# A change to a kernel

A Trainium2 kernel in raw Bass for eight cores. Each change is traced through the code before it is run; then its result is given, and at the end why.

## The inputs

From the reference program:

~~~python
kernel_name = 'mk_prb_d1_jaxref_1024_361a39'
def setup_inputs(seed: int = 0):
    np.random.seed(seed)
    _w = jnp.asarray
    def _L0_attn_setup():
        import jax, jax.numpy as jnp
        import numpy as np
        D_MODEL = 1024
        D_STATE = 128
        BATCH = 8
        SEQ = 4096
        key = jax.random.key(seed)
        ks = jax.random.split(key, 10)
        s = 0.1
        return {'x': jax.random.normal(ks[0], (BATCH, SEQ, D_MODEL), dtype=jnp.float32), 'Wi': jax.random.normal(ks[1], (D_STATE, D_MODEL), dtype=jnp.float32) * 0.02, 'bi': jnp.zeros((D_STATE,), dtype=jnp.float32), 'Ws': jax.random.normal(ks[2], (D_STATE, D_MODEL), dtype=jnp.float32) * 0.02, 'bs': jnp.zeros((D_STATE,), dtype=jnp.float32), 'Wo': jax.random.normal(ks[3], (D_MODEL, D_STATE), dtype=jnp.float32) * 0.02, 'bo': jnp.zeros((D_MODEL,), dtype=jnp.float32), 'A': jax.random.normal(ks[4], (D_STATE, D_STATE), dtype=jnp.float32) * s, 'B': jax.random.normal(ks[5], (D_STATE, D_STATE), dtype=jnp.float32) * s, 'C': jax.random.normal(ks[6], (D_STATE, D_STATE), dtype=jnp.float32) * s}
    _L0_attn_in = _L0_attn_setup()
    def _L0_ffn_setup():
        import jax, jax.numpy as jnp
        import numpy as np
        B, S, H, E, I, K = (2, 2048, 1024, 8, 1024, 2)
        ALPHA, LIMIT = (1.702, 7.0)
        key = jax.random.key(seed)
        ks = jax.random.split(key, 5)
        sc = 0.02
        return {'hidden_states': jax.random.normal(ks[0], (B, S, H), jnp.float32), 'router_weight': jax.random.normal(ks[1], (H, E), jnp.float32) * sc, 'gate_up_proj': jax.random.normal(ks[2], (E, H, 2 * I), jnp.float32) * sc, 'gate_up_proj_bias': jnp.zeros((E, 2 * I), jnp.float32), 'down_proj': jax.random.normal(ks[3], (E, I, H), jnp.float32) * sc, 'down_proj_bias': jnp.zeros((E, H), jnp.float32)}
    _L0_ffn_in = _L0_ffn_setup()
    _d = {
        "L0_attn_x": _L0_attn_in["x"],
        "L0_attn_Wi": _L0_attn_in["Wi"],
        "L0_attn_bi": _L0_attn_in["bi"],
        "L0_attn_Ws": _L0_attn_in["Ws"],
        "L0_attn_bs": _L0_attn_in["bs"],
        "L0_attn_Wo": _L0_attn_in["Wo"],
        "L0_attn_bo": _L0_attn_in["bo"],
        "L0_attn_A": _L0_attn_in["A"],
        "L0_attn_B": _L0_attn_in["B"],
        "L0_attn_C": _L0_attn_in["C"],
        "L0_ffn_router_weight": _L0_ffn_in["router_weight"],
        "L0_ffn_gate_up_proj": _L0_ffn_in["gate_up_proj"],
        "L0_ffn_gate_up_proj_bias": _L0_ffn_in["gate_up_proj_bias"],
        "L0_ffn_down_proj": _L0_ffn_in["down_proj"],
        "L0_ffn_down_proj_bias": _L0_ffn_in["down_proj_bias"],
    }
    _x0 = _d["L0_attn_x"]
    _d["L0_attn_x"] = jax.random.normal(jax.random.fold_in(jax.random.key(seed), 1), (2, 8192, 1024), dtype=_x0.dtype)
    del _x0
    return _d
~~~

## The kernel

This version passes the check below. Parts that the changes do not touch are left out, as marked.

~~~python
import numpy as np
import concourse.bass as bass
import concourse.mybir as mybir
from contextlib import ExitStack
from concourse.bass_utils import run_bass_kernel_spmd
F32 = mybir.dt.float32
BF16 = mybir.dt.bfloat16
I32 = mybir.dt.int32
U32 = mybir.dt.uint32
AX = mybir.AxisListType.X
ALU = mybir.AluOpType
ACT = mybir.ActivationFunctionType
DM = 1024
NTOK = 2048
W = 128
LCH = 32
NCH = NTOK // LCH
WCH = 96
WOFF = W - WCH
NSTEP = WCH + LCH
TW = W + NTOK
NDC = DM // 128
NT = NTOK // 128
# ... lines 24 to 28 left out
NB = 39
GR = 3
NG = NB // GR
NR = 3
GUS = 2 * NI * NDC
GH = GUS // 2
# ... lines 35 to 44 stand in the diff
        self.engine = engine
        self.values = {}
    def inc(self, ins, sem):
        self.values[sem.name] = self.values.get(sem.name, 0) + 1
        ins.then_inc(sem, 1)
        return sem, self.values[sem.name]
    def after(self, mark):
        self.engine.wait_ge(mark[0], mark[1])
def build_nc():
    nc = bass.Bass("TRN2", target_bir_lowering=False)
    def din(name, shape):
        return nc.dram_tensor(name, shape, F32, kind="ExternalInput").ap()
    d_xm = din("xm", [NTOK, DM])
    d_xw = din("xw", [W, DM])
    d_dmask = din("dmask", [128, 1])
    d_eye = din("eye", [128, 128])
    d_AT = din("AT", [128, 128])
    d_BT = din("BT", [128, 128])
    d_CT = din("CT", [128, 128])
    d_WiT = din("WiT", [128, NDC, 128])
    d_WsT = din("WsT", [128, NDC, 128])
    d_WoT = din("WoT", [128, DM])
    d_Wr = din("Wr", [128, NDC, 8])
    d_bi = din("bi", [128, 1])
    d_bs = din("bs", [128, 1])
# ... lines 70 to 81 stand in the diff
    wgu_at = -(-nc.sbuf_base // 32) * 32
    wd_at = wgu_at + 2 * NR * GUS
    with ExitStack() as es:
        def sb(name, shape, dt):
            return es.enter_context(nc.sbuf_tensor(name, shape, dt))
        def ps(name, shape, dt):
            return es.enter_context(nc.psum_tensor(name, shape, dt))
        def sem(name):
            return es.enter_context(nc.semaphore(name))
        wgu = sb("wgu", [128, NR * GUS], BF16)
        wd = sb("wd", [128, NR * DNS], BF16)
        xg = sb("xg", [128, GR, DM], BF16)
        mix = sb("mix", [128, 13 * 512], BF16)
        actT = sb("actT", [128, GR, DM], BF16)
        zbuf = sb("zbuf", [128, 3, DM], BF16)
        SPb = sb("SPb", [128, 1 + TW], BF16)
        Dt = sb("Dt", [128, TW + LCH], BF16)
        G = sb("G", [128, NTOK], BF16)
# ... lines 100 to 104 left out
        sI16 = sb("sI16", [128, 128], BF16)
        sI32 = sb("sI32", [128, 128], F32)
        sWoT = sb("sWoT", [128, DM], BF16)
        sWr = sb("sWr", [128, NDC, 8], BF16)
        sbi = sb("sbi", [128, 1], F32)
        sbs = sb("sbs", [128, 1], F32)
        brow = sb("brow", [56, 2 * NI], BF16)
        sdm = sb("sdm", [128, 1], F32)
# ... lines 113 to 119 stand in the diff
        epst = sb("epst", [128, 1], F32)
        ohm = sb("ohm", [128, NT, 8], BF16)
# ... lines 122 to 128 stand in the diff
        lx0 = sb("lx0", [128, NG, NR], U32)
        lx1 = sb("lx1", [128, NG, NR], U32)
        lxd = sb("lxd", [128, NG, NR], U32)
        pgu = [ps("pg0", [128, 512], F32), ps("pu0", [128, 512], F32),
               ps("pg1", [128, 512], F32), ps("pu1", [128, 512], F32)]
        py = [ps("py0", [128, 512], F32), ps("py1", [128, 512], F32)]
        ptr = ps("ptr", [128, 1024], BF16)
        pch = ps("pch", [128, 512], F32)
# ... lines 137 to 141 left out
        tmpi = wd[:, 2 * DNS + TW:3 * DNS].bitcast(I32)
        def tm(lo, shape, of=tmp):
            n = 1
            for k in shape:
                n *= k
            names = "abc"[:len(shape)]
            flat = of[:, lo:lo + n]
            if len(shape) == 1:
                return flat
            return flat.rearrange("p (%s) -> p %s" % (" ".join(names), " ".join(names)),
                                  **{x: k for x, k in zip(names, shape)})
        r8 = [tm(128 * i, [NT, 8]) for i in range(3)]
        oh = tm(384, [2, NT, 8])
        smask = tm(640, [8, NT])
        m12 = tm(768, [4, NT])
        wk = tm(832, [2, NT])
        slot = tm(864, [2, NT])
        slotp = tm(896, [2, NT])
        sloti = tm(928, [2, NT], tmpi)
# ... lines 161 to 166 stand in the diff
        gexp = tm(2144, [NG, 9])
        gev = tm(2272, [NG, 9])
        lis = tm(2400, [NG, NR])
        bsrc = tm(2144, [136])
        brest = tm(2304, [136])
# ... lines 172 to 174 left out
        xT = mix[:, 3584:3584 + GR * DM].rearrange("p (i f) -> p i f", f=DM)
        ohp = mix[:, 0:4096].rearrange("p (k t f) -> p k t f", k=2, f=128)
        eqb = mix[:, 4096:4096 + 32 * NB].rearrange("p (i b) -> p i b", b=NB)
        rmap = wgu[:, GUS:GUS + 32 * NB * 4].rearrange("p (i b v) -> p i b v", b=NB, v=4)
        sWiT = actT[:, 0].rearrange("p (d f) -> p d f", f=128)
        sWsT = actT[:, 1].rearrange("p (d f) -> p d f", f=128)
        sdbo = brow[0:11, 0:DM]
        sgub = brow[32:56, :]
        ys_bf = SPb[:, 0:NTOK]
        w11 = Dt[0:11, 0:NTOK]
        pxt = [ptr[:], py[1][:].bitcast(BF16)]
        plog = pgu[3][:, 0:128].rearrange("p (t e) -> p t e", e=8)
        prank = py[0][:, 0:128].rearrange("p (t e) -> p t e", e=8)
        ptot = py[0][:, 128:256].rearrange("p (t e) -> p t e", e=8)
        pmap = pgu[2][:, 0:NB * 4].rearrange("p (b v) -> p b v", v=4)
        def XN(t):
            return xg[:, 0] if t == NT else wgu[:, t * DM:(t + 1) * DM]
        def XR(t):
            at = (t // 4) * GUS + (t % 4) * 2 * DM if t < 12 else GH + (t - 12) * 2 * DM
            return wgu[:, at:at + 2 * DM].bitcast(F32)
# ... lines 195 to 200 stand in the diff
        s_wr = sem("s_wr")
        s_proj = sem("s_proj")
        s_const = sem("s_const")
        s_late = sem("s_late")
        s_x = [sem("s_x%d" % i) for i in range(NT + 1)]
# ... lines 206 to 216 left out
        s_z = [sem("s_z%d" % i) for i in range(3)]
        s_zr = [sem("s_zr%d" % i) for i in range(8)]
        s_y = sem("s_y")
# ... lines 220 to 225 left out
        s_map = sem("s_map")
        s_gu = sem("s_gu")
        s_ta = sem("s_ta")
        s_dn = sem("s_dn")
        s_tx = sem("s_tx")
# ... lines 231 to 236 stand in the diff
        s_u = sem("s_u")
        s_sp = sem("s_sp")
        s_sigw = sem("s_sigw")
        s_ae = sem("s_ae")
        s_sig = sem("s_sig")
        s_yev = sem("s_yev")
        s_step = sem("s_step")
        s_w11 = sem("s_w11")
        s_ys = sem("s_ys")
        s_v = sem("s_v")
# ... lines 247 to 254 left out
        s_idx = sem("s_idx")
        s_tab = sem("s_tab")
        s_lx = sem("s_lx")
        s_wtm = sem("s_wtm")
        s_gate = sem("s_gate")
        s_up = sem("s_up")
        s_tw = sem("s_tw")
# ... lines 262 to 267 stand in the diff
        XND = 16 * NT // 2
# ... lines 269 to 275 stand in the diff
            for dst, src in [(sWiT, d_WiT), (sWsT, d_WsT), (sbi[:], d_bi), (sbs[:], d_bs)]:
                g.dma_start(dst, src).then_inc(s_proj, 16)
            for dst, src in [(sAT[:], d_AT), (sBT[:], d_BT), (sCT[:], d_CT), (sdm[:], d_dmask),
                             (stri[:], d_tri), (rc[:], d_rc), (sI32[:], d_eye)]:
                g.dma_start(dst, src).then_inc(s_const, 16)
            g.wait_ge(s_x[NT], 16)
            g.dma_start(wd[:, 0:DNS], d_Wd[0:128, :]).then_inc(s_wd, 16)
            g.dma_start(sWoT[:], d_WoT).then_inc(s_late, 16)
            g.dma_start(brow[0:8, 0:DM], d_dbr).then_inc(s_late, 16)
            g.wait_ge(s_xnd[0], XND)
            g.wait_ge(s_xt, NT // 2)
            g.dma_start(wgu[:, 0:GH], d_W0[0:128, :]).then_inc(s_w0, 16)
            g.wait_ge(s_xnd[1], XND)
            g.wait_ge(s_xt, NT)
# ... lines 290 to 296 stand in the diff
                g.indirect_dma_start(out=xg[:, j % GR], out_offset=None, in_=d_xn,
                                     in_offset=bass.IndirectOffsetOnAxis(ap=gidx[:, j:j + 1], axis=0),
                                     bounds_check=last_token, oob_is_err=True).then_inc(s_xg[j % GR], 16)
            def load(dst, src, index, k, arrived):
                for place in range(1 if k == 0 else 0, NR):
                    g.indirect_dma_start(out=dst(place), out_offset=None, in_=src,
                                         in_offset=bass.IndirectOffsetOnAxis(ap=index[:, k, place:place + 1], axis=0),
                                         bounds_check=last_weight, oob_is_err=False).then_inc(arrived, 16)
            def load0(k):
# ... lines 306 to 308 left out
                else:
                    g.wait_ge(s_gu, 6 * k - 3)
                load(lambda p: wgu[:, p * GUS:p * GUS + GH], d_W0, lx0, k, s_l0)
            def load1(k):
                if k > 0:
                    g.wait_ge(s_gu, 6 * k)
# ... lines 315 to 321 left out
                load(lambda p: wd[:, p * DNS:(p + 1) * DNS], d_Wd, lxd, k, s_ld)
            gather(0)
            load0(0)
            gather(1)
# ... lines 326 to 347 stand in the diff
            for t in range(NT):
                s.dma_start(X(t), d_xm[t * 128:(t + 1) * 128, :]).then_inc(s_x[t], 16)
            s.dma_start(X(NT), d_xw[:, :]).then_inc(s_x[NT], 16)
            s.wait_ge(s_split, 3)
            for k in range(3):
                s.dma_start(d_gub[k], bpart[:, k, 0:128]).then_inc(s_bout, 16)
                s.dma_start(d_bo[k], bpart[:, k, 128:136]).then_inc(s_bout, 16)
# ... lines 355 to 377 stand in the diff
            def load_offset(name, table, top):
                reg = t.alloc_register(name)
                t.reg_load(reg, table)
                return reg, t.snap(reg, donate=True, min_val=0, max_val=2 * top,
                                   guaranteed_mod_val=0, out_of_modulus=1024)
            def ring_matmul(out, lhs, tile, at, value, o, start, stop):
                rhs = tile[:, bass.ds((value + 2 * o) // 2, 512)]
                ins = t.matmul(out, lhs, rhs, start=start, stop=stop, skip_group_check=True)
                t.free_register(lowered.lower(rhs.offset * 2 + at))
                return ins
            def x_transposes(tc):
# ... lines 389 to 393 left out
                for dc in range(NDC):
                    ins = t.transpose(pxt[tc % 2][:, dc * 128:(dc + 1) * 128],
                                      XN(tc)[:, dc * 128:(dc + 1) * 128], sI16[:])
                ins.then_inc(s_xt, 1)
            def logits(tc):
# ... lines 399 to 401 left out
                for dc in range(NDC):
                    ins = t.matmul(plog[:, tc, :], xfm[:, tc % 8, dc, :], sWr[:, dc, :],
                                   start=(dc == 0), stop=(dc == NDC - 1), skip_group_check=True)
                ins.then_inc(s_log, 1)
            def u_and_sp(q):
# ... lines 407 to 414 left out
                for dc in range(NDC):
                    ins = t.matmul(pgu[0][:, 0:n], sWiT[:, dc, :], xfm[:, c0:c0 + nt, dc, :],
                                   start=(dc == 0), stop=(dc == NDC - 1))
# ... lines 418 to 420 left out
                for dc in range(NDC):
                    ins = t.matmul(pgu[1][:, 0:n], sWsT[:, dc, :], xfm[:, c0:c0 + nt, dc, :],
                                   start=(dc == 0), stop=(dc == NDC - 1))
                ins.then_inc(s_ms, 1)
            def D_rows(q):
                n = 512 if q < 4 else 128
                c0 = W + 512 * q if q < 4 else 0
                bank = pgu[2 - 2 * (q % 2)]
# ... lines 429 to 433 left out
                elif q >= 2:
                    t.wait_ge(s_D, q - 1)
                t.matmul(bank[:, 0:n], sAT[:], SPb[:, c0:c0 + n],
                         start=True, stop=False, skip_group_check=True)
                t.matmul(bank[:, 0:n], sBT[:], u_bf[:, c0:c0 + n],
                         start=False, stop=True, skip_group_check=True).then_inc(s_md, 1)
# ... lines 440 to 449 left out
            def chain(n):
                if n == 0:
                    t.wait_ge(s_D, 5)
                else:
                    t.wait_ge(s_step, n)
                if n % 8 == 0:
                    b0 = WOFF + n
                    inj = Dt[:, b0:b0 + NTOK].rearrange("p (c l) -> p l c", l=LCH)[:, 0:8, :]
                    t.matmul(pch[:].rearrange("p (l c) -> p l c", c=NCH), sI16[:], inj,
                             start=True, stop=False, skip_group_check=True)
                if n == 0:
                    rhs = gz[:]
                elif n <= WCH:
                    rhs = gw[:, ((n - 1) % 2) * NCH:((n - 1) % 2) * NCH + NCH]
                else:
                    rhs = G[:, n - 1 - WCH:NTOK:LCH]
                t.matmul(pch[:, (n % 8) * NCH:(n % 8 + 1) * NCH], sAT[:], rhs,
                         start=False, stop=True, skip_group_check=True).then_inc(s_mstep, 1)
            for n in range(PRE[0]):
                chain(n)
            t.wait_ge(s_cnt, 1)
            t.matmul(py[0][:, 128:256], ones[:], ohm[:].rearrange("p t e -> p (t e)"),
                     start=True, stop=True, skip_group_check=True)
            t.matmul(py[0][:, 0:128], stri[:, 0], ohm[:].rearrange("p t e -> p (t e)"),
                     start=True, stop=True, skip_group_check=True).then_inc(s_rank, 1)
            for n in range(PRE[0], PRE[0] + PRE[1]):
                chain(n)
            for i in range(2 * NT):
                if i % NT == 0:
                    t.wait_ge(s_ohp, 2 + 2 * (i // NT))
                ins = t.matmul(pgu[2][:, 0:NB * 4], ohp[:, i // NT, i % NT, :],
# ... lines 481 to 483 left out
            def bank_free(k, turn):
                if turn > 0 and TURNS[turn - 1] >= 6 and k == NG - 1:
# ... lines 486 to 488 left out
                elif TURNS[turn - 1] < 6:
# ... lines 490 to 492 left out
            def x_group(k, i):
# ... lines 494 to 496 left out
                elif i == 0:
# ... lines 498 to 500 left out
                for q in range(NDC):
                    ins = t.transpose(ptr[:, q * 128:(q + 1) * 128], xg[:, i, q * 128:(q + 1) * 128], sI16[:])
                ins.then_inc(s_tx, 1)
            def act_group(k, u):
                bank_free(k, TURNS.index(u))
                t.wait_ge(s_act, 6 * k + u + 1)
                for q in range(4):
# ... lines 508 to 519 stand in the diff
                    else:
# ... lines 521 to 528 stand in the diff
                    else:
                        t.wait_ge(s_w11, q)
# ... lines 531 to 554 stand in the diff
                h, i = divmod(u, GR)
                j = GR * k + i
                n = 6 * k + u
                if i == 0:
# ... lines 559 to 567 left out
                pg, pu = pgu[2 * (n % 2)], pgu[2 * (n % 2) + 1]
                oe = ohe[32:56, j:j + 1].to_broadcast([24, 128])
                t.matmul(pg[:], oe, sgub[:, h * 512:(h + 1) * 512],
                         start=True, stop=False, skip_group_check=True)
                t.matmul(pu[:], oe, sgub[:, NI + h * 512:NI + (h + 1) * 512],
                         start=True, stop=False, skip_group_check=True)
                for dc in range(NDC):
                    o = h * GH + dc * 1024
                    lhs = xT[:, i, dc * 128:(dc + 1) * 128]
                    ring_matmul(pg[:], lhs, wgu, wgu_at, at, o, False, dc == NDC - 1)
                    ins = ring_matmul(pu[:], lhs, wgu, wgu_at, at, o + 512, False, dc == NDC - 1)
# ... lines 579 to 587 stand in the diff
                unit = 6 + i
                if i == 0:
                    if k == 0:
                        t.wait_ge(s_wd, 16)
                    t.wait_ge(s_ld, 16 * (2 + NR * k))
                reg, at = load_offset("dn%d" % j, rgt[0:1, 1, j:j + 1], (NR - 1) * DNS)
                for n in range(2):
                    if j > 0:
                        t.wait_ge(s_yev, 2 * j - 1 + n)
                    for ic in range(NDC):
                        if n == 0 and ic % 4 == 0:
                            t.wait_ge(s_ae, 6 * k + i + 1 + 3 * (ic // 4))
                        ins = ring_matmul(py[n][:], actT[:, i, ic * 128:(ic + 1) * 128], wd, wd_at, at,
# ... lines 601 to 608 stand in the diff
                        x_group(k + 1, i)
                t.free_register(reg)
            for n in range(PRE[0] + PRE[1], NPRE):
                chain(n)
            t.wait_ge(s_tab, 3)
            t.wait_ge(s_bias, 32)
            for i in range(GR):
                x_group(0, i)
            for k in range(NG):
                for u in range(6):
# ... lines 619 to 624 stand in the diff
        def _(v):
            c = Count(v)
            v.memset(gz[:], 0.0).then_inc(s_init, 1)
            v.memset(epst[:], EPS).then_inc(s_init, 1)
# ... lines 629 to 636 left out
            def moments(tc):
                b = tc % 2
                v.wait_ge(s_x[tc], 16)
# ... lines 640 to 645 left out
            def normalize(tc):
# ... lines 647 to 650 left out
                c.inc(v.tensor_scalar(XN(tc), X(tc), mv[:, b, 0:1], sd[:, b, 1:2],
                                      ALU.subtract, ALU.mult), s_xn)
# ... lines 653 to 669 left out
            down8 = rc[:, 78:86].unsqueeze(1).to_broadcast([128, NT, 8])
            def bc8(a):
                return a.unsqueeze(2).to_broadcast([128, NT, 8])
            def one_hot(k, src, best):
                m = c.inc(v.reduce_max(m12[:, best], src, AX), s_v)
                c.after(m)
                m = c.inc(v.tensor_tensor(r8[1], src, bc8(m12[:, best]), ALU.is_equal), s_v)
# ... lines 677 to 681 left out
                return c.inc(v.tensor_tensor(oh[:, k], r8[2], bc8(m12[:, 2]), ALU.is_equal), s_v)
# ... lines 683 to 686 left out
            m = c.inc(v.scalar_tensor_tensor(r8[0], oh[:, 0], -1e30, plog, ALU.mult, ALU.add), s_v)
# ... lines 688 to 699 left out
            m = c.inc(v.tensor_tensor_scan(r8[0].rearrange("p t e -> p (t e)"),
                                           smask.rearrange("p e t -> p (e t)"),
                                           r8[1].rearrange("p t e -> p (t e)"), 0.0, ALU.mult, ALU.add), s_v)
            c.after(m)
            m = c.inc(v.tensor_tensor(cmpk, cum[:, :, NT - 1:NT].to_broadcast([128, 8, 15]),
                                      rc[:, 94:109].unsqueeze(1).to_broadcast([128, 8, 15]), ALU.is_gt), s_v)
# ... lines 706 to 709 left out
            m = c.inc(v.tensor_scalar(ex8[:, 1, 0:8], ex8[:, 0, 0:8], 1.0, None, ALU.add), s_v)
            c.after(m)
            m = c.inc(v.tensor_tensor_scan(ex8[:, 3, 0:8], rc[:, 86:94], ex8[:, 1, 0:8], 0.0,
                                           ALU.mult, ALU.add), s_v)
# ... lines 714 to 717 left out
            m = c.inc(v.scalar_tensor_tensor(r8[1], first.unsqueeze(1).to_broadcast([128, NT, 8]), 128.0,
                                             r8[2], ALU.mult, ALU.add), s_v)
# ... lines 720 to 722 left out
            m = c.inc(v.tensor_mul(r8[1], r8[0], oh[:, 0]), s_v)
            m2 = c.inc(v.tensor_mul(r8[2], r8[0], oh[:, 1]), s_v)
            c.after(m)
            c.inc(v.reduce_sum(slot[:, 0], r8[1], AX), s_v)
# ... lines 727 to 745 stand in the diff
            mw = c.inc(v.tensor_sub(vals[:, :, :, 3], wk, vals[:, :, :, 2]), s_v)
            c.after(m)
            slot32 = slot.rearrange("p k t -> p (k t)")
            m = c.inc(v.tensor_tensor(eqb, rc[:, 39:78].unsqueeze(1).to_broadcast([128, 32, NB]),
                                      slot32.unsqueeze(2).to_broadcast([128, 32, NB]), ALU.is_equal), s_v)
            c.after(m)
            c.after(mw)
            for k in range(2):
                c.inc(v.tensor_tensor(ohp[:, k], stri[:, 1].unsqueeze(1).to_broadcast([128, NT, 128]),
                                      slotp[:, k].unsqueeze(2).to_broadcast([128, NT, 128]),
                                      ALU.is_equal), s_ohp)
                sl = slice(k * NT, (k + 1) * NT)
                c.inc(v.tensor_mul(rmap[:, sl], eqb[:, sl].unsqueeze(3).to_broadcast([128, NT, NB, 4]),
                                   vals[:, k].unsqueeze(2).to_broadcast([128, NT, NB, 4])), s_ohp)
            iob = rc[:, 0:39]
            m = c.inc(v.tensor_tensor(ge[:, :, 0:8], iob.unsqueeze(2).to_broadcast([128, NB, 8]),
                                      first.unsqueeze(1).to_broadcast([128, NB, 8]), ALU.is_ge), s_v)
            c.after(m)
            m = c.inc(v.reduce_sum(fj[:, 0], ge[:, :, 0:8], AX), s_v)
            c.after(m)
            c.inc(v.tensor_scalar(ohe[32:56], fj[32:56, 0], rc[32:56, 160:161], None, ALU.is_equal), s_tab)
            def ring(dst, lo):
                m = c.inc(v.tensor_mul(li24, ge[:, :, 0:8],
                                       rc[:, lo:lo + 8].unsqueeze(1).to_broadcast([128, NB, 8])), s_v)
                c.after(m)
                m = c.inc(v.reduce_sum(fj[:, 1 + dst], li24, AX), s_v)
                c.after(m)
                return c.inc(v.tensor_copy(rgt[:, dst], fj[:, 1 + dst]), s_tab)
            m = ring(0, 109)
            c.after(m)
            ring(1, 117)
# ... lines 777 to 787 stand in the diff
            c.after(m2)
            c.inc(v.tensor_add(wtm[:, :, 0:8], r8[0], r8[1]), s_wtm)
            grp = ex8[:, 0, 0:8]
            old = ex8[:, 3, 0:8]
            many = tm(1664, [8, 13])
            m = c.inc(v.tensor_tensor(many, first.unsqueeze(2).to_broadcast([128, 8, 13]),
                                      rc[:, 135:148].unsqueeze(1).to_broadcast([128, 8, 13]), ALU.is_ge), s_v)
# ... lines 795 to 797 left out
            m = c.inc(v.tensor_tensor(many, ex8[:, 2, 0:8].unsqueeze(2).to_broadcast([128, 8, 13]),
                                      rc[:, 134:147].unsqueeze(1).to_broadcast([128, 8, 13]), ALU.is_gt), s_v)
# ... lines 800 to 802 left out
            def load_index(dst, due):
                m = c.inc(v.tensor_tensor(ex8[:, 1, 0:8], due, old, ALU.max), s_v)
                c.after(m)
                m = c.inc(v.tensor_tensor(gexp, rc[:, 0:NG].unsqueeze(2).to_broadcast([128, NG, 9]),
                                          ex8[:, 1, 0:9].unsqueeze(1).to_broadcast([128, NG, 9]),
                                          ALU.is_equal), s_v)
                c.after(m)
                m = c.inc(v.tensor_mul(gev, gexp, rc[:, 125:134].unsqueeze(1).to_broadcast([128, NG, 9])), s_v)
# ... lines 811 to 813 left out
                return c.inc(v.tensor_scalar(dst, lis, BIG, None, ALU.add), s_lx)
            m = load_index(lxd[:], grp)
            c.after(m)
            m = c.inc(v.tensor_tensor(grp, grp, rc[:, 148:156], ALU.subtract), s_v)
# ... lines 818 to 821 left out
            def xt_out(k, i):
                v.wait_ge(s_tx, GR * k + i + 1)
                c.inc(v.tensor_copy(xT[:, i], ptr[:]), s_xT)
            for i in range(GR):
                xt_out(0, i)
            def elementwise(n):
                gt, sg, ut = el_g[n % 2], el_s[n % 2], el_u[n % 3]
                v.wait_ge(s_gu, n + 1)
                if n >= 2:
                    v.wait_ge(s_act, n - 1)
                c.inc(v.tensor_scalar(gt, pgu[2 * (n % 2)][:], LIMIT, None, ALU.min), s_gate)
                if n >= 3:
                    v.wait_ge(s_ta, n - 2)
                mu = c.inc(v.tensor_scalar(ut, pgu[2 * (n % 2) + 1][:], LIMIT, -LIMIT, ALU.min, ALU.max), s_up)
                v.wait_ge(s_sig, n + 1)
                m = c.inc(v.tensor_mul(sg, gt, sg), s_tw)
# ... lines 838 to 861 stand in the diff
            c = Count(a)
            def std(tc):
                b = tc % 2
                a.wait_ge(s_var, tc + 1)
# ... lines 866 to 879 left out
            def u_and_sp(q):
# ... lines 881 to 883 left out
                c.inc(a.activation(u_bf[:, c0:c0 + n], pgu[0][:, 0:n], ACT.Identity, bias=sbi[:]), s_u)
                a.wait_ge(s_ms, q + 1)
                c.inc(a.activation(SPb[:, 1 + c0:1 + c0 + n], pgu[1][:, 0:n], ACT.Identity, bias=sbs[:]), s_sp)
# ... lines 887 to 896 left out
            for q in range(5):
                n = 512 if q < 4 else 128
                c0 = W + 512 * q if q < 4 else 0
                bank = pgu[2 - 2 * (q % 2)]
                a.wait_ge(s_md, q + 1)
                if q < 4:
                    c.inc(a.copy(Dt[:, c0:c0 + n], bank[:, 0:n]), s_D)
                else:
                    c.inc(a.activation(Dt[:, 0:n], bank[:, 0:n], ACT.Copy, scale=sdm[:, 0:1]), s_D)
            def chain(n):
                a.wait_ge(s_mstep, n + 1)
                if n < WCH:
                    dst = gw[:, (n % 2) * NCH:(n % 2) * NCH + NCH]
                else:
                    dst = G[:, n - WCH:NTOK:LCH]
                c.inc(a.activation(dst, pch[:, (n % 8) * NCH:(n % 8 + 1) * NCH], ACT.Tanh), s_step)
            for n in range(PRE[0]):
                chain(n)
            a.wait_ge(s_dw, 1)
# ... lines 916 to 931 stand in the diff
                i, h = u % GR, u // GR
                a.wait_ge(s_ta, 6 * k + u + 1)
                c.inc(a.copy(actT[:, i, h * 512:(h + 1) * 512], ptr[:, 0:512]), s_ae)
            def sigmoid(n):
                a.wait_ge(s_gate, n + 1)
                c.inc(a.activation(el_s[n % 2], el_g[n % 2], ACT.Sigmoid, scale=ALPHA), s_sig)
# ... lines 938 to 944 stand in the diff
                                   scale=wsl[:, b:b + 1]), s_yev)
            for k in range(NG):
                for u in range(6):
                    if u == 0 and k > 0:
# ... lines 949 to 970 stand in the diff
    rc[:, 78:86] = 8 - np.arange(8)
    rc[:, 86:94] = 1
    rc[:, 94:109] = 128 * np.arange(1, 16)
    g = np.array([e % NR for e in range(NEXP)]) * GUS * 2
    d = np.array([e % NR for e in range(NEXP)]) * DNS * 2
    rc[:, 109:117] = np.diff(g, prepend=0)
    rc[:, 117:125] = np.diff(d, prepend=0)
    for m in range(1, NEXP):
        rc[:, 125 + m] = m * 128 + p - BIG
    rc[:, 134:148] = GR * np.arange(14)
# ... lines 981 to 987 stand in the diff
                L0_ffn_router_weight, L0_ffn_gate_up_proj, L0_ffn_gate_up_proj_bias,
                L0_ffn_down_proj, L0_ffn_down_proj_bias):
    f = lambda a: np.ascontiguousarray(np.asarray(a), dtype=np.float32)
    x = f(L0_attn_x).reshape(16384, DM)
# ... lines 992 to 998 left out
    com["eye"] = np.eye(128, dtype=np.float32)
    com["AT"] = np.ascontiguousarray(A.T)
    com["BT"] = np.ascontiguousarray(B.T)
    com["CT"] = np.ascontiguousarray(C.T)
    com["WiT"] = np.ascontiguousarray(Wi.T.reshape(NDC, 128, 128).transpose(1, 0, 2))
    com["WsT"] = np.ascontiguousarray(Ws.T.reshape(NDC, 128, 128).transpose(1, 0, 2))
    com["WoT"] = np.ascontiguousarray(Wo.T)
    com["Wr"] = np.ascontiguousarray(Wr.reshape(NDC, 128, 8).transpose(1, 0, 2))
# ... lines 1007 to 1009 left out
    for h in range(2):
        com["W%d" % h] = np.ascontiguousarray(gu[:, :, :, :, h]).reshape(NEXP * 128, GUS // 2)
    com["Wd"] = np.ascontiguousarray(dwn.reshape(NEXP, NDC, 128, DM).transpose(0, 2, 1, 3)).reshape(NEXP * 128, DNS)
    gb = np.concatenate([gub[:, 0::2], gub[:, 1::2]], axis=1)
    com["bias"] = np.concatenate([gb.reshape(128, 128), bo.reshape(128, 8)], axis=1)
    com["dbr"] = np.ascontiguousarray(dwb)
    tri = np.zeros((128, 2, 128), np.float32)
    tri[:, 0] = np.triu(np.ones((128, 128), np.float32), 1)
    tri[:, 1] = np.arange(128)
    com["tri"] = tri
    com["consts"] = constants()
    in_maps = []
    for c in range(8):
        m = dict(com)
        r0 = c * NTOK
        m["xm"] = np.ascontiguousarray(x[r0:r0 + NTOK])
        if c % 4 == 0:
            m["xw"] = np.zeros((W, DM), np.float32)
            m["dmask"] = np.zeros((128, 1), np.float32)
        else:
            m["xw"] = np.ascontiguousarray(x[r0 - W:r0])
            m["dmask"] = np.ones((128, 1), np.float32)
# ... lines 1032 to 1034 left out
def kernel(**inputs):
# ... lines 1036 to 1039 left out
    out = np.concatenate([np.asarray(res.results[c]["y"]) for c in range(8)], axis=0)
    return out.reshape(2, 8192, DM)
~~~

## The check

Each version is built for the chip and then run in the instruction-level simulator with its race detector on. The run must end, and the outputs must be finite and agree with the reference within bounds. A version can fail by a data race, a semaphore race, a deadlock, NaN or inf, wrong values, a read of memory that it has not written, or a refusal by the build. The simulator fills memory that was never written with NaN and refuses most reads of bytes that still belong to an earlier tile. The race detector takes semaphore waits and drains, with what follows from them, as order. Queue order serves between TensorE's matmuls and transposes, except in the row-tile case below; on another engine it does not order a compute instruction's write after an earlier compute instruction's read, whatever the distance. It also counts as data races, when nothing orders them, two engines on one PSUM bank and 32-partition quadrant, reads included; two matmuls from different row tiles of one tiling mode into one bank and quadrant; and two Pool instructions in which different Q7 cores both read or both write the same 16 partitions, the cores being counted from each operand's start partition. A wait on an engine's compute instruction covers its earlier compute instructions. Most reads of SBUF or PSUM bytes last written under another tensor's name are refused, padding included.

## Change 1, to the kernel above

~~~diff
--- before.py
+++ after.py
@@ -35,10 +35,9 @@
 DNS = NI * NDC
 BIG = 4096.0
 UNITS = 9
+YS_G = 6
 PRE = (6, 12, 6)
 NPRE = sum(PRE)
-YS_S = UNITS * (NG - 1) + 1
-W11_S = YS_S + 4
 TURNS = (0, 1, 2, 3, 4, 6, 5, 7, 8)
 class Count:
     def __init__(self, engine):
@@ -70,12 +69,12 @@
     d_bias = din("bias", [128, 136])
     d_dbr = din("dbr", [NEXP, DM])
     d_tri = din("tri", [128, 2, 128])
-    d_rc = din("consts", [128, 192])
+    d_rc = din("consts", [128, 200])
     d_W0 = din("W0", [NEXP * 128, GUS // 2])
     d_W1 = din("W1", [NEXP * 128, GUS // 2])
     d_Wd = din("Wd", [NEXP * 128, DNS])
     d_y = nc.dram_tensor("y", [NTOK, DM], F32, kind="ExternalOutput").ap()
-    d_z = nc.dram_tensor("z", [NB * 128, DM], BF16, kind="Internal").ap()
+    d_z = nc.dram_tensor("z", [2 * NTOK + 128, DM], BF16, kind="Internal").ap()
     d_xn = nc.dram_tensor("xn", [NTOK, DM], BF16, kind="Internal").ap()
     d_gub = nc.dram_tensor("gub", [3, 128, 128], BF16, kind="Internal").ap()
     d_bo = nc.dram_tensor("bo3", [3, 128, 8], BF16, kind="Internal").ap()
@@ -113,7 +112,7 @@
         bpart = sb("bpart", [128, 3, 136], BF16)
         stri = sb("stri", [128, 2, 128], BF16)
         ones = sb("ones", [128, 128], BF16)
-        rc = sb("rc", [128, 192], F32)
+        rc = sb("rc", [128, 200], F32)
         bn = sb("bn", [128, 2, 2, 6], F32)
         mv = sb("mv", [128, 2, 2], F32)
         sd = sb("sd", [128, 2, 2], F32)
@@ -122,7 +121,7 @@
         wtm = sb("wtm", [128, NT, 11], F32)
         vals = sb("vals", [128, 2, NT, 4], BF16)
         gidx = sb("gidx", [128, NB], U32)
-        zidx = sb("zidx", [128, 2, NT], U32)
+        sidx = sb("sidx", [128, NB], U32)
         wsl = sb("wsl", [128, NB], F32)
         rgt = sb("rgt", [128, 2, NB], U32)
         ohe = sb("ohe", [56, NB], BF16)
@@ -161,6 +160,7 @@
         ex8 = tm(960, [4, 16])
         cmpk = tm(1024, [8, 15])
         fj = tm(1152, [4, NB])
+        fji = tm(1152, [4, NB], tmpi)
         ge = tm(1312, [NB, 9])
         li24 = tm(1664, [NB, 8])
         pm_sb = tm(1984, [NB, 4])
@@ -195,6 +195,8 @@
         def ZR(t, k):
             at = (1 + t % 8 // 4) * GUS + GH + (t % 4 * 2 + k) * DM
             return wgu[:, at:at + DM]
+        def att_bank(n):
+            return pch if n < 10 or n % 5 == 0 else pgu[(n - 11) % 5]
         def X(t):
             return xwt if t == NT else xln[:, t * DM:(t + 1) * DM]
         s_eye = sem("s_eye")
@@ -231,6 +233,7 @@
         s_mstep = sem("s_mstep")
         s_mw = sem("s_mw")
         s_mys = sem("s_mys")
+        s_mat = sem("s_mat")
         s_cmb = sem("s_cmb")
         s_std = sem("s_std")
         s_xfm = sem("s_xfm")
@@ -262,6 +265,7 @@
         s_act = sem("s_act")
         s_xT = sem("s_xT")
         s_state = sem("s_state")
+        s_xa = sem("s_xa")
         s_out = sem("s_out")
         block = es.enter_context(nc.Block())
         N_CONST = 7
@@ -269,7 +273,7 @@
         @block.gpsimd
         def _(g):
             last_token = g.to_reg(NTOK - 1)
-            last_slot = g.to_reg(NB * 128 - 1)
+            last_row = g.to_reg(2 * NTOK + 127)
             last_weight = g.to_reg(NEXP * 128 - 1)
             g.dma_start(sI16[:], d_eye).then_inc(s_eye, 16)
             g.dma_start(sWr[:], d_Wr).then_inc(s_wr, 16)
@@ -290,7 +294,7 @@
             g.dma_start(wgu[:, GH:GUS], d_W1[0:128, :]).then_inc(s_w1, 16)
             def gather(j):
                 if j == 0:
-                    g.wait_ge(s_idx, 2)
+                    g.wait_ge(s_idx, 1)
                     g.wait_ge(s_xt, NT + 1)
                 if j >= GR:
                     g.wait_ge(s_tx, j - GR + 1)
@@ -326,22 +330,29 @@
             gather(2)
             load1(0)
             loadd(0)
+            def scatter(b):
+                if b == 0:
+                    g.wait_ge(s_idx, 3)
+                else:
+                    g.wait_ge(s_z[(b - 1) % 3], 16 * ((b - 1) // 3 + 1))
+                g.wait_ge(s_yev, 2 * (b + 1))
+                g.indirect_dma_start(out=d_z, out_offset=bass.IndirectOffsetOnAxis(ap=sidx[:, b:b + 1], axis=0),
+                                     in_=zbuf[:, b % 3], in_offset=None, bounds_check=last_row,
+                                     oob_is_err=True).then_inc(s_z[b % 3], 16)
             for k in range(1, NG):
                 for i in range(GR):
                     gather(GR * k + i)
+                if k > 1:
+                    scatter(GR * (k - 1) - 1)
                 load0(k)
                 load1(k)
+                scatter(GR * (k - 1))
+                scatter(GR * (k - 1) + 1)
                 loadd(k)
-            g.wait_ge(s_gu, 6 * NG)
+            for b in range(NB - GR - 1, NB):
+                scatter(b)
             for i in range(3):
                 g.wait_ge(s_z[i], 16 * NG)
-            for i in range(NT):
-                if i >= 8:
-                    g.wait_ge(s_cmb, 2 * (i - 7))
-                for k in range(2):
-                    g.indirect_dma_start(out=ZR(i, k), out_offset=None, in_=d_z,
-                                         in_offset=bass.IndirectOffsetOnAxis(ap=zidx[:, k, i:i + 1], axis=0),
-                                         bounds_check=last_slot, oob_is_err=True).then_inc(s_zr[i % 8], 16)
         @block.sync
         def _(s):
             s.dma_start(bsrc, d_bias).then_inc(s_bsrc, 16)
@@ -355,23 +366,19 @@
             s.wait_ge(s_bout, 96)
             s.dma_start(sgub, d_gub.rearrange("k (e c) f -> (k e) (c f)", e=8)).then_inc(s_bias, 16)
             s.dma_start(brow[8:11, 0:DM], d_bo.rearrange("k p f -> k (p f)")).then_inc(s_bias, 16)
-            def z_out(b):
-                s.wait_ge(s_yev, 2 * (b + 1))
-                s.dma_start(d_z[b * 128:(b + 1) * 128, :], zbuf[:, b % 3]).then_inc(s_z[b % 3], 16)
-            for b in range(NB - GR):
-                z_out(b)
             for i in range(NT):
                 if i == 0:
                     s.wait_ge(s_gu, 6 * NG - 3)
                 if i == 12:
                     s.wait_ge(s_gu, 6 * NG)
                 s.dma_start(XR(i), d_xm[i * 128:(i + 1) * 128, :]).then_inc(s_x[i], 16)
-            for b in range(NB - GR, NB):
-                z_out(b)
+            for i in range(3):
+                s.wait_ge(s_z[i], 16 * NG)
             for i in range(NT):
-                s.wait_ge(s_out, 2 * (i + 1))
-                s.dma_start(d_y[i * 128:(i + 1) * 128, :], XR(i)).then_inc(s_y, 16)
-            s.wait_ge(s_y, 16 * NT)
+                if i >= 8:
+                    s.wait_ge(s_cmb, 2 * (i - 7))
+                for k in range(2):
+                    s.dma_start(ZR(i, k), d_z[k * NTOK + i * 128:k * NTOK + (i + 1) * 128, :]).then_inc(s_zr[i % 8], 16)
         @block.tensor
         def _(t):
             lowered = t.get_value_cache()
@@ -508,12 +515,12 @@
                     ins = t.transpose(ptr[:, q * 128:(q + 1) * 128],
                                       el_u[u % 3][:, q * 128:(q + 1) * 128], sI16[:])
                 ins.then_inc(s_ta, 1)
-            def background(k, unit):
-                n = UNITS * k + unit
-                if NPRE + n < NSTEP:
-                    chain(NPRE + n)
-                elif YS_S <= n < W11_S:
-                    q = n - YS_S
+            def background(k, unit, b):
+                n = NPRE + 2 * (UNITS * k + unit) + b
+                if n < NSTEP:
+                    chain(n)
+                elif k == YS_G and b == 0 and 1 <= unit < 5:
+                    q = unit - 1
                     if q == 0:
                         t.wait_ge(s_step, NSTEP)
                         t.wait_ge(s_state, 4)
@@ -521,8 +528,8 @@
                         t.wait_ge(s_ys, q)
                     t.matmul(pch[:], sCT[:], G[:, q * 512:(q + 1) * 512],
                              start=True, stop=True).then_inc(s_mys, 1)
-                elif W11_S <= n:
-                    q = n - W11_S
+                elif k == YS_G and b == 0 and unit >= 5:
+                    q = unit - 5
                     if q == 0:
                         t.wait_ge(s_ys, 4)
                         t.wait_ge(s_wtm, 1)
@@ -531,24 +538,36 @@
                     for i in range(4):
                         ins = t.transpose(pch[0:11, i * 128:(i + 1) * 128], wtm[:, q * 4 + i, :], sI32[:])
                     ins.then_inc(s_mw, 1)
-            def combine(n):
+                elif k == NG - 1 and unit >= 4:
+                    attention(2 * (unit - 4) + b)
+            def attention(n):
                 i, h = divmod(n, 2)
                 cols = slice(h * 512, (h + 1) * 512)
                 if n == 0:
                     t.wait_ge(s_w11, 4)
-                    t.wait_ge(s_ys, 4)
                     t.wait_ge(s_late, 32)
+                elif n <= 10:
+                    t.wait_ge(s_xa, n)
+                elif n < 15:
                     t.wait_ge(s_up, 6 * NG)
-                if n >= 4:
-                    t.wait_ge(s_out, n - 3)
-                bank = pgu[n % 4]
+                else:
+                    t.wait_ge(s_xa, n - 4)
+                bank = att_bank(n)
                 t.matmul(bank[:], ys_bf[:, i * 128:(i + 1) * 128], sWoT[:, cols],
                          start=True, stop=False, skip_group_check=True)
                 t.matmul(bank[:], w11[:, i * 128:(i + 1) * 128], sdbo[:, cols],
-                         start=False, stop=False, skip_group_check=True)
+                         start=False, stop=True, skip_group_check=True).then_inc(s_mat, 1)
+            def combine(n):
+                i, h = divmod(n, 2)
+                cols = slice(h * 512, (h + 1) * 512)
+                if n < 4:
+                    t.wait_ge(s_xa, 2 * NT)
+                else:
+                    t.wait_ge(s_out, n - 3)
                 if h == 0:
                     t.wait_ge(s_zr[i % 8], 32 * (i // 8 + 1))
-                t.matmul(bank[:], sI16[:], ZR(i, 0)[:, cols], start=False, stop=False, skip_group_check=True)
+                bank = pgu[n % 4]
+                t.matmul(bank[:], sI16[:], ZR(i, 0)[:, cols], start=True, stop=False, skip_group_check=True)
                 t.matmul(bank[:], sI16[:], ZR(i, 1)[:, cols],
                          start=False, stop=True, skip_group_check=True).then_inc(s_cmb, 1)
             def gate_up(k, u):
@@ -579,9 +598,11 @@
                     if dc == NDC - 1:
                         ins.then_inc(s_gu, 1)
                     if dc == 2:
-                        background(k, u)
+                        background(k, u, 0)
                     if dc == 3 and u >= 2:
                         act_group(k, u - 2)
+                    if dc == 5:
+                        background(k, u, 1)
                 t.free_register(reg)
             def down(k, i):
                 j = GR * k + i
@@ -601,8 +622,8 @@
                                           ic * 1024 + n * 512, ic == 0, ic == NDC - 1)
                         if ic == NDC - 1:
                             ins.then_inc(s_dn, 1)
-                        if ic == 3 and n == 0:
-                            background(k, unit)
+                        if ic == 3:
+                            background(k, unit, n)
                     if n == 0 and i < 2:
                         act_group(k, 4 + i)
                     elif n == (i < 2) and k + 1 < NG:
@@ -619,6 +640,8 @@
                     gate_up(k, u)
                 for i in range(GR):
                     down(k, i)
+            for n in range(10, 2 * NT):
+                attention(n)
             for n in range(2 * NT):
                 combine(n)
         @block.vector
@@ -727,19 +750,17 @@
             c.after(m2)
             m = c.inc(v.reduce_sum(slot[:, 1], r8[2], AX), s_v)
             c.after(m)
-            mz = c.inc(v.tensor_copy(zidx[:], slot), s_idx)
             m = c.inc(v.tensor_copy(sloti, slot), s_v)
             c.after(m)
             m = c.inc(v.tensor_scalar(sloti, sloti, 127, None, ALU.bitwise_and), s_v)
             c.after(m)
             m = c.inc(v.tensor_copy(slotp, sloti), s_v)
             c.after(m)
-            c.after(mz)
             m = c.inc(v.tensor_sub(slot, slot, slotp), s_v)
             v.wait_ge(s_sigw, 1)
             mw = c.inc(v.tensor_scalar(wk[:, 1], wk[:, 0], -1.0, 1.0, ALU.mult, ALU.add), s_v)
             c.inc(v.tensor_copy(vals[:, :, :, 0], rc[:, 158:159].unsqueeze(2).to_broadcast([128, 2, NT])), s_v)
-            c.inc(v.tensor_copy(vals[:, :, :, 1], rc[:, 161:177].unsqueeze(1).to_broadcast([128, 2, NT])), s_v)
+            c.inc(v.tensor_copy(vals[:, :, :, 1], rc[:, 161:193].rearrange("p (k t) -> p k t", k=2)), s_v)
             c.after(mw)
             mw = c.inc(v.tensor_copy(vals[:, :, :, 2], wk), s_v)
             c.after(mw)
@@ -777,11 +798,17 @@
             v.wait_ge(s_map, 1)
             m = c.inc(v.tensor_copy(pm_sb, pmap), s_v)
             c.after(m)
-            m = c.inc(v.scalar_tensor_tensor(fj[:, 0], pm_sb[:, :, 1], 128.0, pm_sb[:, :, 0],
+            m = c.inc(v.scalar_tensor_tensor(fj[:, 3], pm_sb[:, :, 1], 128.0, pm_sb[:, :, 0],
                                              ALU.mult, ALU.add), s_v)
             c.after(m)
-            c.inc(v.tensor_scalar(gidx[:], fj[:, 0], -1.0, 0.0, ALU.add, ALU.max), s_idx)
+            m = c.inc(v.tensor_scalar(fji[:, 2], fj[:, 3], -1.0, None, ALU.add), s_v)
+            c.after(m)
+            c.inc(v.tensor_scalar(gidx[:].bitcast(I32), fji[:, 2], NTOK - 1, None, ALU.bitwise_and), s_idx)
             c.inc(v.tensor_add(wsl[:], pm_sb[:, :, 2], pm_sb[:, :, 3]), s_idx)
+            m = c.inc(v.tensor_scalar(fj[:, 1], fj[:, 3], 0.0, rc[:, 159:160], ALU.is_equal, ALU.mult), s_v)
+            c.after(m)
+            m = c.inc(v.scalar_tensor_tensor(sidx[:], fj[:, 3], -1.0, fj[:, 1], ALU.add, ALU.add), s_idx)
+            c.after(m)
             c.after(m_wtm)
             m = c.inc(v.tensor_mul(r8[0], oh[:, 0], bc8(wk[:, 0])), s_v)
             m2 = c.inc(v.tensor_mul(r8[1], oh[:, 1], bc8(wk[:, 1])), s_v)
@@ -838,24 +865,35 @@
                 c.after(mu)
                 c.after(m)
                 c.inc(v.scalar_tensor_tensor(ut, ut, 1.0, sg, ALU.add, ALU.mult), s_act)
+            def attention(n):
+                i, h = divmod(n, 2)
+                cols = slice(h * 512, (h + 1) * 512)
+                v.wait_ge(s_mat, n + 1)
+                if h == 0:
+                    v.wait_ge(s_x[i], 32)
+                c.inc(v.tensor_add(XR(i)[:, cols], att_bank(n)[:], XR(i)[:, cols]), s_xa)
             for k in range(NG):
-                if k == NG - 1:
+                if k == YS_G:
                     v.wait_ge(s_step, NSTEP)
                     for q in range(4):
                         sl = slice(q * 512, (q + 1) * 512)
                         c.inc(v.tensor_add(G[:, sl], G[:, sl], SPb[:, 1 + W + q * 512:1 + W + (q + 1) * 512]),
                               s_state)
                 for u in range(6):
+                    if k == NG - 1 and u >= 4:
+                        attention(2 * (u - 4))
+                        attention(2 * (u - 4) + 1)
                     elementwise(6 * k + u)
                 if k + 1 < NG:
                     for i in range(GR):
                         xt_out(k + 1, i)
+            for n in range(4, 2 * NT):
+                attention(n)
             for n in range(2 * NT):
                 i, h = divmod(n, 2)
                 cols = slice(h * 512, (h + 1) * 512)
                 v.wait_ge(s_cmb, n + 1)
-                if h == 0:
-                    v.wait_ge(s_x[i], 32)
+                v.wait_ge(s_xa, n + 1)
                 c.inc(v.tensor_add(XR(i)[:, cols], pgu[n % 4][:], XR(i)[:, cols]), s_out)
         @block.scalar
         def _(a):
@@ -916,16 +954,16 @@
             c.inc(a.activation(wk[:, 0], m12[:, 3], ACT.Sigmoid), s_sigw)
             for n in range(PRE[0], NPRE):
                 chain(n)
-            def background(k, unit):
-                n = UNITS * k + unit
-                if NPRE + n < NSTEP:
-                    chain(NPRE + n)
-                elif YS_S <= n < W11_S:
-                    q = n - YS_S
+            def background(k, unit, b):
+                n = NPRE + 2 * (UNITS * k + unit) + b
+                if n < NSTEP:
+                    chain(n)
+                elif k == YS_G and b == 0 and 1 <= unit < 5:
+                    q = unit - 1
                     a.wait_ge(s_mys, q + 1)
                     c.inc(a.copy(ys_bf[:, q * 512:(q + 1) * 512], pch[:]), s_ys)
-                elif W11_S <= n:
-                    q = n - W11_S
+                elif k == YS_G and b == 0 and unit >= 5:
+                    q = unit - 5
                     a.wait_ge(s_mw, q + 1)
                     c.inc(a.copy(w11[:, q * 512:(q + 1) * 512], pch[0:11, :]), s_w11)
             def act_out(k, u):
@@ -938,7 +976,7 @@
             def y_out(b, h):
                 a.wait_ge(s_dn, 2 * b + h + 1)
                 if b == 0:
-                    a.wait_ge(s_idx, 3)
+                    a.wait_ge(s_idx, 2)
                 if b >= 3 and h == 0:
                     a.wait_ge(s_z[b % 3], 16 * (b // 3))
                 c.inc(a.activation(zbuf[:, b % 3, h * 512:(h + 1) * 512], py[h][:], ACT.Copy,
@@ -949,22 +987,28 @@
                         y_out(GR * k - 1, 1)
                     if u > 0:
                         sigmoid(6 * k + u - 1)
-                    background(k, u)
+                    background(k, u, 0)
                     if u >= 2:
                         act_out(k, u - 2)
+                    background(k, u, 1)
                 for i in range(GR):
                     if i == 0:
                         sigmoid(6 * k + 5)
                     else:
                         y_out(GR * k + i - 1, 1)
-                    background(k, 6 + i)
+                    background(k, 6 + i, 0)
                     if i < 2:
                         act_out(k, 4 + i)
                     y_out(GR * k + i, 0)
+                    background(k, 6 + i, 1)
             y_out(NB - 1, 1)
+            for i in range(NT):
+                a.wait_ge(s_out, 2 * (i + 1))
+                a.dma_start(d_y[i * 128:(i + 1) * 128, :], XR(i)).then_inc(s_y, 16)
+            a.wait_ge(s_y, 16 * NT)
     return nc
 def constants():
-    rc = np.zeros((128, 192), np.float32)
+    rc = np.zeros((128, 200), np.float32)
     p = np.arange(128, dtype=np.float32)
     rc[:, 0:39] = np.arange(39)
     rc[:, 39:78] = 128 * np.arange(39)
@@ -981,7 +1025,8 @@
     rc[:, 150:156] = 1
     rc[:, 158] = p + 1
     rc[:, 160] = p % 8 + 1
-    rc[:, 161:177] = np.arange(16)
+    rc[:, 159] = 2 * NTOK + 1 + p
+    rc[:, 161:193] = np.arange(32)
     return rc
 def prep_inputs(L0_attn_x, L0_attn_Wi, L0_attn_bi, L0_attn_Ws, L0_attn_bs,
                 L0_attn_Wo, L0_attn_bo, L0_attn_A, L0_attn_B, L0_attn_C,
~~~

### Trace

1. The diff in order.
 - `YS_G = 6` replaces `YS_S`/`W11_S`. `d_rc`/`rc` widen to 200 columns and `d_z` becomes 2·2048+128 = 4224 rows.
 - `zidx` becomes `sidx [128, 39]`. `fji` is an int32 view of `fj`; `att_bank`, `s_mat` and `s_xa` are new.
 - Pool: `last_row` = 4223, gather waits `s_idx` 1, new `scatter(b)`, final z gathers removed.
 - Sync: `z_out` and the y stores go; plain ZR loads come in.
 - TensorE: `background(k, unit, b)` runs twice per unit; `attention(n)` is split out of `combine(n)`.
 - VectorE: `zidx` and `mz` go; new index arithmetic; `attention`; state add at `k == YS_G`.
 - ScalarE: two background calls per unit, `s_idx` 2, y stores. `constants()` gains column 159 and 161:193.

2. Index values. `vals[..., 1]` is t + 16k from `rc[:, 161:193]`, at most 31, and `vals[..., 0]` is p+1, at most 128. Both are exact in bf16. So `fj[:, 3]` = 128(t+16k)+p+1: 1..4096 for a filled slot, 0 for an empty one.
 - `gidx` = (fj3−1) & 2047: the token, or −1 & 2047 = 2047 for an empty slot, within `last_token`.
 - `sidx`: filled gives 0..4095; empty gives −1 + 4097 + p = 4096+p, at most 4223, equal to `last_row`.
 Each (k, token) row is written once, and padding rows differ by partition, so no index repeats within one scatter. Padding has `wsl` = 0 on finite data.

3. Does `fji[:, 2]` overwrite `fj[:, 2]` while `ring(1, 117)`'s last `tensor_copy` still reads it, its return value being dropped? Between them stand `m = c.inc(v.tensor_copy(pm_sb, pmap), s_v)` and `c.after(m)`. That later VectorE mark covers the earlier copy. `fj[:, 1]` and `fj[:, 3]` are covered alike. Each new read-after-write has its own `c.after(m)`: before `fji`, before `gidx`, before `sidx`. `fj` ends at 1152+156 = 1308, below `ge` at 1312. The removed `c.after(mz)` guarded the zidx read of `slot`; the remaining reader `sloti` is followed by its own wait.

4. `s_idx` now counts gidx 1, wsl 2, sidx 3. Gather waits 1, `y_out` waits 2, `scatter(0)` waits 3. All increments come from VectorE in order.

5. Scatter coverage and ordering. k=1 issues 0, 1; k=2 issues 2, 3, 4; k=12 issues 32, 33, 34; the tail is `range(35, 39)`. Every b appears once. Scatter b waits for scatter b−1's full count, `s_z[(b-1) % 3]` ≥ 16((b−1)//3+1), so the shared padding rows are never written concurrently. `s_yev` ≥ 2(b+1) means both halves of `zbuf[:, b % 3]` are complete, and `y_out(b, 0)` waits 16·(b//3) before rewriting the slot. The Trainium skill says only the full semaphore count means the data landed; these waits use it.

6. Can Pool block on a scatter that needs later Pool work? For k=1, gathers 3..5 and `load0(1)`, `load1(1)` precede `scatter(0)`, which needs only group 0's down. `scatter(1)` needs `y_out(1, 1)`, which ScalarE issues in down(0, 2). `loadd(1)` follows, before down(1). At k=2, `scatter(2)` needs `y_out(2, 1)` at unit 0 of group 1, whose weights from load0(1) are issued. `y_out(5, 0)` needs scatter 2, issued after gathers 6..8, which wait only on `x_group(1, i)` in down(0). At the end `y_out(38, 0)` needs scatter 35, free of later Pool work. The waits in `loadd` are left out but its text is unchanged. No cycle appears.

7. Background counts. n = 24 + 2(9k+unit) + b stays below 128 until 9k+unit = 51, that is k=5, unit 6, with n = 126, 127. Both engines use the same formula, so chain ends before group 6. Within a unit TensorE issues b=0 at dc 2, `act_group` at dc 3, b=1 at dc 5; ScalarE runs background 0, `act_out`, background 1. Background 1's chain waits on `s_step` from background 0, which needs nothing later from TensorE. In down, b=1 sits in the n=1 half; ScalarE first does `y_out(j, 0)`, which needs only the n=0 half. Consistent.

8. Group 6: ys at units 1..4, w11 at units 5..8, four each, b=0 only. VectorE's state add there waits `s_step` 128; TensorE waits `s_state` 4, so `ys_bf` overwriting `SPb` follows the add's reads. w11 overwrites `Dt` only after `s_mw`, later than the last injection matmul (n=120) on TensorE.

9. Early attention, group 12. Units 4..8 give n = 0..9, all in `pch`. n=0 waits `s_w11` 4, so the last ScalarE read of pch is done; `s_ys` 4 was met earlier on TensorE. n=1..10 wait `s_xa` n, serialising the bank.
 Is there a deadlock with VectorE's placement? VectorE runs attention 0, 1 after elementwise(75), needing `s_gu` 76 and sigmoid(75), neither of which needs TensorE's unit 4 to pass dc 5. Attention 2, 3 follow elementwise(76), which needs `s_gu` 77 and sigmoid(76) at ScalarE's unit 5 start; TensorE's dc 5 of unit 5 waits on exactly this and nothing comes back. Attention 4 follows elementwise(77), whose sigmoid opens down on ScalarE. `s_x[0]` reaches 32 after `s_gu` 75, already past. It cannot lock.

10. Late attention. Banks: 10 pch, 11..14 pgu0..3, 15 pch, 16 pgu0, 19 pgu3, 31 pgu0. n=11..14 wait `s_up` 78, covering VectorE's gate and up reads of all four. n≥15 wait `s_xa` n−4, meaning attention n−5, the bank's last user, has been read. Combine 0..3 wait `s_xa` 32, so all pgu are free; n≥4 wait `s_out` n−3, the same bank four back. Every new group starts with `start=True`, and one group is open per bank. VectorE's add takes one PSUM input.

11. XR and ZR. XR(0..11) go into half 0 of the three places after `s_gu` 75, XR(12..15) into place 0 half 1 after 78. ZR lies in half 1 of places 1 and 2; its loads follow the 78 wait and all `s_z` at 16·13. Reuse at i≥8 waits `s_cmb` 2(i−7), covering the reads of i−8. `s_zr` is awaited at its full 32 and 64. VectorE's final add waits `s_xa` n+1, ordering the same-engine reread of XR, and ScalarE's stores wait `s_out` 2(i+1), with `s_y` at 256 at the end.

12. Build legality: SBUF grows 32 bytes for rc and 28 for sidx per partition. `gidx[:].bitcast(I32)` receives an integer AND on int32 input, a same-width operation. No removed name survives in the printed lines.

13. Nothing found fails. The riskiest new access is the repeated scatter into `d_z`'s padding rows beside zbuf reuse, closed by `g.wait_ge(s_z[(b - 1) % 3], 16 * ((b - 1) // 3 + 1))`; next is pch shared by attention 0..10, closed by `t.wait_ge(s_xa, n)`. The forecast is a pass, with the left-out load waits as the remaining doubt.

Verdict before the run: it passes the check (chance of passing: 88 in 100).

### Result

The version passed the check. It also gave the right result on a Trainium2 chip.

## Why change 1 passed

A near version failed with a data race:

~~~text
RaceCondition: Single-core race (core 0)
WRITE(z) without proper synchronization with prior op WRITE(z) that updates s_z0 to 208, but this WRITE only waited on s_z0 >= 192. Both are SDMA packets (numbered per (queue, engine) ring, over the whole run, in the order their producers registered them): prior is packet #207 on SWDGE queue 0 (qPoolDynamic) engine 0; current is packet #208 on SWDGE queue 0 (qPoolDynamic) engine 0: same ring (engine 0), but no packet from #207 up to (not including) #208 carries DMB or WB, and a bit on the later packet itself orders nothing before it. Remedy: DMB or WB on the earlier packet (or one between them [cut]
[cut]
~~~

From that version to this one:

~~~diff
--- before.py
+++ after.py
@@ -334,4 +334,6 @@
                 if b == 0:
                     g.wait_ge(s_idx, 3)
+                else:
+                    g.wait_ge(s_z[(b - 1) % 3], 16 * ((b - 1) // 3 + 1))
                 g.wait_ge(s_yev, 2 * (b + 1))
                 g.indirect_dma_start(out=d_z, out_offset=bass.IndirectOffsetOnAxis(ap=sidx[:, b:b + 1], axis=0),
~~~

The easiest place to break was `scatter(b)`. Change 1 sends every empty slot to a row given by `rc[:, 159] = 2 * NTOK + 1 + p`, so all blocks with empty slots share rows 4096 to 4223 of `d_z`. Two such scatters in flight write the same bytes.

The line that keeps this right is `g.wait_ge(s_z[(b - 1) % 3], 16 * ((b - 1) // 3 + 1))`: scatter b starts only after scatter b-1's full count.

The near version lacked only that line. Its message names a write bringing `s_z0` to 208, the thirteenth scatter on that semaphore, so b = 36. The later write had waited only for 192, the value `y_out(36, 0)` asks before refilling the zbuf slot. The later write is likely scatter 37; the message gives no row or block number, and likely both blocks hold padding.

The rule is in the message and the Trainium skill's DMA page: the same ring does not order two DMA writes, the completion semaphore does. The printed ZR loads read only rows below 4096, so the shared rows are never read; harm from the near version on a chip is not run.

The trace in hindsight. The forecast was right. Step 5 decided it: it saw that the shared padding rows are written by several scatters and quoted the wait that orders them, the same wait whose absence the near version's run reports. Step 2 supplied the basis, the row range 4096 to 4223 for empty slots. The counts recomputed, among them 208 for `s_z`, 51 as the last chain unit, 78 for `s_up` and `s_gu`, and the attention bank cycle of five, all agree with the code.



Step 6 rested in part on left-out waits in `loadd`. The result settles that doubt about a cycle, along with the pch sharing in steps 9 and 10.

To carry over. When a change turns disjoint DMA stores into indirect scatters with shared dump rows, check that each scatter is ordered after the full completion of every earlier scatter that can hit those rows; here the wait that protects the source buffer's reuse covers scatter b-3 but not b-1 or b-2, and the same queue does not order such writes.
